# Reordering the second-layer tiles, issuing the scratch writes earlier, and moving the second dense layer and most of the output sum into the last block's contraction

A Trainium2 kernel in raw Bass, reviewed for correctness before it was run.

## The reference

~~~python
import numpy as np
import jax
import jax.numpy as jnp
def _softmax(x, axis=-1):
    return jax.nn.softmax(x, axis=axis)
def _gelu(x):
    return jax.nn.gelu(x, approximate=True)
def _silu(x):
    return jax.nn.silu(x)
def _sigmoid(x):
    return jax.nn.sigmoid(x)
def _layernorm(x, axis=-1, eps=1e-05):
    m = jnp.mean(x, axis=axis, keepdims=True)
    v = jnp.var(x, axis=axis, keepdims=True)
    return (x - m) / jnp.sqrt(v + eps)
def _scatter_add(tgt, idx, src, axis=0):
    return tgt.at[idx].add(src)
def _segment_sum(src, seg, n):
    return jax.ops.segment_sum(src, seg, n)
kernel_name = 'mk_rec_standalone_d1_rec_r8_c05700'
def setup_inputs(seed: int=0):
    np.random.seed(seed)
    _w = jnp.asarray
    def _rec_inputs():
        import jax
        import jax.numpy as jnp
        _rk = jax.random.key(seed)
        r_feat_index = jnp.stack([jax.random.randint(jax.random.fold_in(jax.random.fold_in(_rk, 1), 0), (512,), 128, 999854, jnp.int32), jax.random.randint(jax.random.fold_in(jax.random.fold_in(_rk, 1), 1), (512,), 18, 999393, jnp.int32), jax.random.randint(jax.random.fold_in(jax.random.fold_in(_rk, 1), 2), (512,), 148, 999903, jnp.int32), jax.random.randint(jax.random.fold_in(jax.random.fold_in(_rk, 1), 3), (512,), 200, 999311, jnp.int32), jax.random.randint(jax.random.fold_in(jax.random.fold_in(_rk, 1), 4), (512,), 1, 999794, jnp.int32), jax.random.randint(jax.random.fold_in(jax.random.fold_in(_rk, 1), 5), (512,), 64, 999412, jnp.int32), jax.random.randint(jax.random.fold_in(jax.random.fold_in(_rk, 1), 6), (512,), 6, 999510, jnp.int32), jax.random.randint(jax.random.fold_in(jax.random.fold_in(_rk, 1), 7), (512,), 200, 999878, jnp.int32), jax.random.randint(jax.random.fold_in(jax.random.fold_in(_rk, 1), 8), (512,), 81, 999921, jnp.int32), jax.random.randint(jax.random.fold_in(jax.random.fold_in(_rk, 1), 9), (512,), 341, 999959, jnp.int32), jax.random.randint(jax.random.fold_in(jax.random.fold_in(_rk, 1), 10), (512,), 145, 999174, jnp.int32), jax.random.randint(jax.random.fold_in(jax.random.fold_in(_rk, 1), 11), (512,), 403, 999909, jnp.int32), jax.random.randint(jax.random.fold_in(jax.random.fold_in(_rk, 1), 12), (512,), 92, 999937, jnp.int32), jax.random.randint(jax.random.fold_in(jax.random.fold_in(_rk, 1), 13), (512,), 679, 999945, jnp.int32), jax.random.randint(jax.random.fold_in(jax.random.fold_in(_rk, 1), 14), (512,), 3, 999785, jnp.int32), jax.random.randint(jax.random.fold_in(jax.random.fold_in(_rk, 1), 15), (512,), 62, 999689, jnp.int32), jax.random.randint(jax.random.fold_in(jax.random.fold_in(_rk, 1), 16), (512,), 71, 999716, jnp.int32), jax.random.randint(jax.random.fold_in(jax.random.fold_in(_rk, 1), 17), (512,), 441, 999883, jnp.int32), jax.random.randint(jax.random.fold_in(jax.random.fold_in(_rk, 1), 18), (512,), 978, 999449, jnp.int32), jax.random.randint(jax.random.fold_in(jax.random.fold_in(_rk, 1), 19), (512,), 23, 999437, jnp.int32), jax.random.randint(jax.random.fold_in(jax.random.fold_in(_rk, 1), 20), (512,), 49, 999715, jnp.int32), jax.random.randint(jax.random.fold_in(jax.random.fold_in(_rk, 1), 21), (512,), 158, 999991, jnp.int32), jax.random.randint(jax.random.fold_in(jax.random.fold_in(_rk, 1), 22), (512,), 11, 999779, jnp.int32), jax.random.randint(jax.random.fold_in(jax.random.fold_in(_rk, 1), 23), (512,), 436, 999500, jnp.int32), jax.random.randint(jax.random.fold_in(jax.random.fold_in(_rk, 1), 24), (512,), 29, 999811, jnp.int32), jax.random.randint(jax.random.fold_in(jax.random.fold_in(_rk, 1), 25), (512,), 21, 124982, jnp.int32), jax.random.randint(jax.random.fold_in(jax.random.fold_in(_rk, 1), 26), (512,), 39, 999483, jnp.int32), jax.random.randint(jax.random.fold_in(jax.random.fold_in(_rk, 1), 27), (512,), 131, 999906, jnp.int32), jax.random.randint(jax.random.fold_in(jax.random.fold_in(_rk, 1), 28), (512,), 232, 999509, jnp.int32), jax.random.randint(jax.random.fold_in(jax.random.fold_in(_rk, 1), 29), (512,), 30, 998972, jnp.int32), jax.random.randint(jax.random.fold_in(jax.random.fold_in(_rk, 1), 30), (512,), 39, 124968, jnp.int32), jax.random.randint(jax.random.fold_in(jax.random.fold_in(_rk, 1), 31), (512,), 275, 999919, jnp.int32), jax.random.randint(jax.random.fold_in(jax.random.fold_in(_rk, 1), 32), (512,), 28, 999409, jnp.int32), jax.random.randint(jax.random.fold_in(jax.random.fold_in(_rk, 1), 33), (512,), 171, 999881, jnp.int32), jax.random.randint(jax.random.fold_in(jax.random.fold_in(_rk, 1), 34), (512,), 363, 999826, jnp.int32), jax.random.randint(jax.random.fold_in(jax.random.fold_in(_rk, 1), 35), (512,), 135, 999604, jnp.int32), jax.random.randint(jax.random.fold_in(jax.random.fold_in(_rk, 1), 36), (512,), 276, 999885, jnp.int32), jax.random.randint(jax.random.fold_in(jax.random.fold_in(_rk, 1), 37), (512,), 444, 999830, jnp.int32), jax.random.randint(jax.random.fold_in(jax.random.fold_in(_rk, 1), 38), (512,), 42, 999317, jnp.int32)], axis=1)
        return r_feat_index
    r_feat_index = _rec_inputs()
    def _L0_rec_setup():
        import jax, jax.numpy as jnp
        import numpy as np
        B, F, D = (512, 39, 16)
        V = 125000
        H1, H2 = (128, 128)
        INPUT_DIM = F * D
        FC_DIM = H1 // 2 + H2
        DEEP = [400, 400]
        BN_EPS = 1e-05
        def _bn(x, g, b):
            m = x.mean(axis=0)
            v = x.var(axis=0)
            return g * (x - m) * jax.lax.rsqrt(v + BN_EPS) + b
        key = jax.random.key(seed)
        ks = jax.random.split(key, 16)
        xav = lambda k, shp: jax.random.normal(k, shp, jnp.float32) * np.sqrt(2.0 / (shp[0] + shp[-1]))
        return {'feat_index': jax.random.randint(ks[0], (B, F), 0, V), 'feat_value': jax.random.uniform(ks[1], (B, F), jnp.float32), 'emb_table': xav(ks[2], (V, D)), 'linear_w': xav(ks[3], (INPUT_DIM, 1)), 'linear_b': jnp.zeros((1,), jnp.float32), 'conv_w1': xav(ks[4], (H1, F, F)), 'conv_b1': jnp.zeros((H1,), jnp.float32), 'conv_w2': xav(ks[5], (H2, H1 // 2, F)), 'conv_b2': jnp.zeros((H2,), jnp.float32), 'deep_w1': xav(ks[6], (INPUT_DIM, DEEP[0])), 'deep_b1': jnp.zeros((DEEP[0],), jnp.float32), 'bn_g1': jnp.ones((DEEP[0],), jnp.float32), 'bn_b1': jnp.zeros((DEEP[0],), jnp.float32), 'deep_w2': xav(ks[7], (DEEP[0], DEEP[1])), 'deep_b2': jnp.zeros((DEEP[1],), jnp.float32), 'bn_g2': jnp.ones((DEEP[1],), jnp.float32), 'bn_b2': jnpp if False else jnp.zeros((DEEP[1],), jnp.float32), 'out_w': xav(ks[8], (1 + FC_DIM + DEEP[1], 1)), 'out_b': jnp.zeros((1,), jnp.float32)}
    _L0_rec_all = _L0_rec_setup()
    _L0_rec_in = {k: v for k, v in _L0_rec_all.items() if k in ('feat_value', 'emb_table', 'linear_w', 'linear_b', 'conv_w1', 'conv_b1', 'conv_w2', 'conv_b2', 'deep_w1', 'deep_b1', 'bn_g1', 'bn_b1', 'deep_w2', 'deep_b2', 'bn_g2', 'bn_b2', 'out_w', 'out_b')}
    del _L0_rec_all
    return {'r_feat_index': r_feat_index, 'L0_rec_feat_value': _L0_rec_in['feat_value'], 'L0_rec_emb_table': _L0_rec_in['emb_table'], 'L0_rec_linear_w': _L0_rec_in['linear_w'], 'L0_rec_linear_b': _L0_rec_in['linear_b'], 'L0_rec_conv_w1': _L0_rec_in['conv_w1'], 'L0_rec_conv_b1': _L0_rec_in['conv_b1'], 'L0_rec_conv_w2': _L0_rec_in['conv_w2'], 'L0_rec_conv_b2': _L0_rec_in['conv_b2'], 'L0_rec_deep_w1': _L0_rec_in['deep_w1'], 'L0_rec_deep_b1': _L0_rec_in['deep_b1'], 'L0_rec_bn_g1': _L0_rec_in['bn_g1'], 'L0_rec_bn_b1': _L0_rec_in['bn_b1'], 'L0_rec_deep_w2': _L0_rec_in['deep_w2'], 'L0_rec_deep_b2': _L0_rec_in['deep_b2'], 'L0_rec_bn_g2': _L0_rec_in['bn_g2'], 'L0_rec_bn_b2': _L0_rec_in['bn_b2'], 'L0_rec_out_w': _L0_rec_in['out_w'], 'L0_rec_out_b': _L0_rec_in['out_b']}
def reference(r_feat_index, L0_rec_feat_value, L0_rec_emb_table, L0_rec_linear_w, L0_rec_linear_b, L0_rec_conv_w1, L0_rec_conv_b1, L0_rec_conv_w2, L0_rec_conv_b2, L0_rec_deep_w1, L0_rec_deep_b1, L0_rec_bn_g1, L0_rec_bn_b1, L0_rec_deep_w2, L0_rec_deep_b2, L0_rec_bn_g2, L0_rec_bn_b2, L0_rec_out_w, L0_rec_out_b):
    import jax
    import jax.numpy as jnp
    def _L0_rec_ref(feat_index, feat_value, emb_table, linear_w, linear_b, conv_w1, conv_b1, conv_w2, conv_b2, deep_w1, deep_b1, bn_g1, bn_b1, deep_w2, deep_b2, bn_g2, bn_b2, out_w, out_b):
        import jax, jax.numpy as jnp
        import numpy as np
        B, F, D = (512, 39, 16)
        V = 125000
        H1, H2 = (128, 128)
        INPUT_DIM = F * D
        FC_DIM = H1 // 2 + H2
        DEEP = [400, 400]
        BN_EPS = 1e-05
        def _bn(x, g, b):
            m = x.mean(axis=0)
            v = x.var(axis=0)
            return g * (x - m) * jax.lax.rsqrt(v + BN_EPS) + b
        e = emb_table[feat_index]
        flat = e.reshape(e.shape[0], -1)
        linear_part = flat @ linear_w + linear_b
        x0 = e
        h1 = jax.nn.relu(jnp.einsum('bhd,bmd,ohm->bod', x0, x0, conv_w1) + conv_b1[None, :, None])
        nxt, hi1 = jnp.split(h1, 2, axis=1)
        h2 = jax.nn.relu(jnp.einsum('bhd,bmd,ohm->bod', nxt, x0, conv_w2) + conv_b2[None, :, None])
        res = jnp.concatenate([hi1, h2], axis=1).sum(axis=2)
        y = jax.nn.relu(_bn(flat @ deep_w1 + deep_b1, bn_g1, bn_b1))
        y = jax.nn.relu(_bn(y @ deep_w2 + deep_b2, bn_g2, bn_b2))
        cat = jnp.concatenate([linear_part, res, y], axis=1)
        return cat @ out_w + out_b
    y = _L0_rec_ref(r_feat_index, L0_rec_feat_value, L0_rec_emb_table, L0_rec_linear_w, L0_rec_linear_b, L0_rec_conv_w1, L0_rec_conv_b1, L0_rec_conv_w2, L0_rec_conv_b2, L0_rec_deep_w1, L0_rec_deep_b1, L0_rec_bn_g1, L0_rec_bn_b1, L0_rec_deep_w2, L0_rec_deep_b2, L0_rec_bn_g2, L0_rec_bn_b2, L0_rec_out_w, L0_rec_out_b)
    return y
_drawn_inputs = setup_inputs
def setup_inputs(seed=0):
    import zlib
    import numpy as np
    out = dict(_drawn_inputs(seed))
    spreads = {'L0_rec_conv_b1': (0.0, 0.1),
     'L0_rec_conv_b2': (0.0, 0.1),
     'L0_rec_deep_b1': (0.0, 2.0),
     'L0_rec_bn_g1': (1.0, 0.2),
     'L0_rec_bn_b1': (0.0, 0.1),
     'L0_rec_deep_b2': (0.0, 2.0),
     'L0_rec_bn_g2': (1.0, 0.2),
     'L0_rec_bn_b2': (0.0, 0.1)}
    factors = {'L0_rec_linear_w': 200.0, 'L0_rec_conv_w1': 200.0, 'L0_rec_conv_w2': 8.0}
    for name, (base, spread) in spreads.items():
        noise = np.random.default_rng([zlib.crc32(name.encode()), seed]).standard_normal(out[name].shape)
        drawn = base * np.exp(spread * noise) if base else spread * noise
        out[name] = jnp.asarray(drawn.astype(out[name].dtype))
    for name, factor in factors.items():
        out[name] = (out[name] * factor).astype(out[name].dtype)
    return out
~~~

## The kernel before

This version passed the check below.

~~~python
import concourse.bass as bass
from concourse import mybir
from contextlib import ExitStack
BATCH, FIELDS, DIM, VOCAB = 512, 39, 16, 125000
H1, H2 = 128, 128
NEXT = H1 // 2
HIDDEN = 400
FLAT = FIELDS * DIM
BN_EPS = 1e-5
ROWS = 64
BLOCKS = BATCH // ROWS
TOK = DIM * ROWS
BANK = 512
CHUNKS = TOK // BANK
HALF_F = (FIELDS + 1) // 2
FLAT_FIELDS = [7, 7, 6]
FLAT_ROWS = [DIM * n for n in FLAT_FIELDS]
FLAT_TILES = [(q, half, DIM * min(n, FIELDS - HALF_F * half - 7 * q))
              for half in range(2) for q, n in enumerate(FLAT_FIELDS)]
OFFSETS = [[3 * t + 1, 3 * t + 2, 3 * t + 3] for t in range(6)] + [[0, 19]]
L1_TILES = len(OFFSETS)
L2_PAIRS = FIELDS // 2
TAIL = L2_PAIRS
L2_ORDER = [TAIL] + list(range(L2_PAIRS))
L2_TILES = len(L2_ORDER)
PER_STEP = L1_TILES + L2_TILES
RING = 9
SPLIT_RING = 7
L1_SPLIT = [1, 3, 5]
L2_SPLIT = [TAIL, 0, 2, 4, 6, 8, 10, 12, 14, 16, 18]
POOL_LOW = {1: [1, 5], 2: [2, 6, 10, 14, 18]}
LAST_WHOLE = {1: [0, 6], 2: [5, 11, 17]}
LAST_POOL_LOW = {1: [1, 3, 5], 2: [0, 2, 4, 6, 8, 10, 12, 14, 16]}
SPLITS_PER_STEP = len(L1_SPLIT) + len(L2_SPLIT)
assert PER_STEP % RING == 0 and SPLITS_PER_STEP % SPLIT_RING == 0
L1_SEQ = [(1, t) for t in range(L1_TILES)]
L2_SEQ = [(2, t) for t in L2_ORDER]
SEQ = L1_SEQ + L2_SEQ + L1_SEQ + (L1_SEQ + L2_SEQ) * (BLOCKS - 2) + L2_SEQ
HID_K = 100
HID_T = HIDDEN // HID_K
def first_of_l1(j):
    return [0, PER_STEP][j] if j < 2 else PER_STEP + L1_TILES + PER_STEP * (j - 2)
def first_of_l2(j):
    return L1_TILES if j == 0 else first_of_l1(j + 1) + (L1_TILES if j < BLOCKS - 1 else 0)
def is_split(s):
    layer, t = SEQ[s]
    if s >= first_of_l1(BLOCKS - 1):
        return t not in LAST_WHOLE[layer]
    return t in (L1_SPLIT if layer == 1 else L2_SPLIT)
def rows_of(tile):
    layer, t = tile
    return FIELDS * len(OFFSETS[t]) if layer == 1 else NEXT if t == TAIL else 128
def splits_before(s):
    return sum(is_split(r) for r in range(s))
def on_pool(s):
    layer, t = SEQ[s]
    if s >= first_of_l1(BLOCKS - 1):
        return t in LAST_POOL_LOW[layer]
    return s >= PER_STEP and t in POOL_LOW[layer]
def loads_landed(s):
    return 16 * (s // RING + 1)
def build(nc, idx, emb, lin_w, lin_b, w1a, w1b, b1, w2, b2, dw1, db1, g1, be1, dw2, db2, g2, be2,
          ow_lin, ow_hi, ow_h2, ow_y, ob, out):
    F32, F32R, I32 = mybir.dt.float32, mybir.dt.float32r, mybir.dt.int32
    ALU, ACT, AX = mybir.AluOpType, mybir.ActivationFunctionType, mybir.AxisListType
    xs = nc.dram_tensor("xs_scratch", [BLOCKS * 2 * FIELDS, TOK], F32).ap()
    def xs_rows(row, groups, group_stride, n, row_stride):
        return bass.AP(xs.tensor, row * TOK, [[group_stride * TOK, groups], [row_stride * TOK, n], [1, TOK]])
    ctx = ExitStack()
    with ctx:
        def sb(name, shape, dt=F32):
            return ctx.enter_context(nc.sbuf_tensor(name, shape, dt))
        def ps(name, shape, dt=F32):
            return ctx.enter_context(nc.psum_tensor(name, shape, dt))
        def sem(name):
            return ctx.enter_context(nc.semaphore(name))
        idx_raw = sb("idx_raw", [128, BLOCKS, HALF_F], I32)
        idx_wrap = sb("idx_wrap", [128, BLOCKS, HALF_F], F32)
        idx_all = sb("idx_all", [128, BLOCKS, HALF_F], I32)
        idx_cur = sb("idx_cur", [128, HALF_F], I32)
        G = sb("G", [128, HALF_F * DIM])
        ident = sb("ident", [128, 128])
        flatT = sb("flatT", [FLAT_ROWS[0], len(FLAT_FIELDS), 2, BATCH])
        xT = sb("xT", [FLAT_ROWS[0], len(FLAT_FIELDS), 2, ROWS])
        ring = sb("ring", [128, RING, TOK])
        zh = sb("zh", [128, SPLIT_RING, TOK], F32R)
        zl = sb("zl", [128, SPLIT_RING, TOK], F32R)
        xa = sb("xa", [3 * FIELDS, TOK])
        hi = sb("hi", [128, TOK])
        h2s = sb("h2s", [128, TOK])
        hi_sum = sb("hi_sum", [128, BATCH])
        h2_sum = sb("h2_sum", [128, BATCH])
        w1s = sb("w1s", [3 * FIELDS, L1_TILES, H1])
        w1b_sb = sb("w1b_sb", [3 * FIELDS, L1_TILES, H1])
        w2s = sb("w2s", [128, L2_TILES, H2])
        w1h = sb("w1h", [3 * FIELDS, L1_TILES, H1], F32R)
        w1l = sb("w1l", [3 * FIELDS, L1_TILES, H1], F32R)
        w2h = sb("w2h", [128, L2_TILES, H2], F32R)
        w2l = sb("w2l", [128, L2_TILES, H2], F32R)
        b1_sb = sb("b1_sb", [H1, 1])
        b1_dup = sb("b1_dup", [128, 1])
        b2_sb = sb("b2_sb", [H2, 1])
        dw1_sb = sb("dw1_sb", [FLAT_ROWS[0], len(FLAT_TILES), HIDDEN + 1])
        dw2_sb = sb("dw2_sb", [HID_K, HID_T, HIDDEN])
        vec = sb("vec", [HID_K, 6, HID_T])
        lb_sb = sb("lb_sb", [HID_K + 1, 1])
        pre = sb("pre", [HID_K, HID_T, BATCH])
        act = sb("act", [HID_K + 1, HID_T, BATCH])
        stats = sb("stats", [HID_K, HID_T, 6])
        mv = sb("mv", [HID_K, HID_T, 2])
        bn = sb("bn", [HID_K, 8, HID_T])
        scale = sb("scale", [HID_K, 2, HID_T])
        shift = sb("shift", [HID_K, 2, HID_T])
        ow_hi_sb = sb("ow_hi_sb", [128, 1])
        ow_h2_sb = sb("ow_h2_sb", [H2, 1])
        ow_y_sb = sb("ow_y_sb", [HID_K + 1, HID_T])
        ob_sb = sb("ob_sb", [1, 1])
        res = sb("res", [1, BATCH])
        p_h1 = ps("p_h1", [H1, TOK])
        p_h2 = ps("p_h2", [H2, TOK])
        p_n = ps("p_n", [128, TOK])
        p_t = ps("p_t", [128, BANK])
        p_e = ps("p_e", [128, BANK])
        p_d = [p_t, p_e]
        s_idx = sem("s_idx")
        s_clamp = sem("s_clamp")
        s_w = sem("s_w")
        s_small = sem("s_small")
        s_ident = sem("s_ident")
        s_cur = sem("s_cur")
        s_gather = sem("s_gather")
        s_zero = sem("s_zero")
        s_sym = sem("s_sym")
        s_wh = sem("s_wh")
        s_wl = sem("s_wl")
        s_tp = sem("s_tp")
        s_te = sem("s_te")
        s_xs = sem("s_xs")
        s_load = [sem(f"s_load{r}") for r in range(RING)]
        s_xa = sem("s_xa")
        s_xa_free = sem("s_xa_free")
        s_z = sem("s_z")
        s_zh = sem("s_zh")
        s_free = [sem(f"s_free{r}") for r in range(RING)]
        s_parts = sem("s_parts")
        s_n = sem("s_n")
        s_n_free = sem("s_n_free")
        s_x = sem("s_x")
        s_l1 = sem("s_l1")
        s_l2 = sem("s_l2")
        s_hi = sem("s_hi")
        s_hi_sum = sem("s_hi_sum")
        s_h2 = sem("s_h2")
        s_h2_sum = sem("s_h2_sum")
        s_dp = sem("s_dp")
        s_pre = sem("s_pre")
        s_bn = sem("s_bn")
        s_eps = sem("s_eps")
        s_root = sem("s_root")
        s_coef = sem("s_coef")
        s_act = sem("s_act")
        s_lin = sem("s_lin")
        s_acc = sem("s_acc")
        s_res = sem("s_res")
        s_out = sem("s_out")
        s_past = sem("s_past")
        def own_wait(eng, semaphore, value):
            eng.wait_ge(semaphore, value)
            eng.sem_inc(s_past, 1)
        block = ctx.enter_context(nc.Block())
        weight_parts = [(w1h[:, 0:6, :], w1l[:, 0:6, :], w1s[:, 0:6, :]),
                        (w1h[0:78, 6, :], w1l[0:78, 6, :], w1s[0:78, 6, :]),
                        (w2h[:, :, :], w2l[:, :, :], w2s[:, :, :])]
        XS_PARTS = [[(0, None, 7), (1, None, 7), (2, 0, 6), (2, 1, 5)], [(0, 0, 7), (1, 0, 7), (2, 0, 5)]]
        XS_WRITES = sum(map(len, XS_PARTS))
        XS_AT = 17
        SMALL = 16 * (4 + 2 * len(FLAT_TILES) + 1 + 6 + 6)
        LAG = 6
        T_AT = 6
        T0_AT = 10
        GATHERS_AHEAD, GATHERS_L1 = 12, 18
        LOW_BEHIND = 2
        H1_SUM = 3
        H2_OUT, H2_SUM = 2, 6
        DEEP1_AT = (0, 3, 6, 9)
        DEEP2_AT = (7, 9, 11, 13)
        def steps(eng, step):
            with eng.Fori(0, BLOCKS - 4) as k:
                step(1, k)
            for j in range(BLOCKS - 3, BLOCKS):
                step(j, 0)
        @block.sync
        def _(sp):
            sp.dma_start(idx_raw[:, :, :], idx).then_inc(s_idx, 16)
            sp.dma_start(w1s[:, 0:6, :], w1a[:, 0:6, :]).then_inc(s_w, 16)
            sp.dma_start(w1s[0:78, 6, :], w1a[0:78, 6, :]).then_inc(s_w, 16)
            sp.dma_start(w1b_sb[:, 0:6, :], w1b[:, 0:6, :]).then_inc(s_w, 16)
            sp.dma_start(w1b_sb[FIELDS:2 * FIELDS, 6, :], w1b[FIELDS:2 * FIELDS, 6, :]).then_inc(s_w, 16)
            sp.dma_start(w2s[:, 0:L2_PAIRS, :], w2[0:128 * L2_PAIRS, :].rearrange("(t p) o -> p t o", p=128)).then_inc(s_w, 16)
            for half in range(2):
                sp.dma_start(w2s[NEXT * half:NEXT * (half + 1), TAIL, :], w2[128 * L2_PAIRS:, :]).then_inc(s_w, 16)
            sp.dma_start(b1_sb[:, :], b1).then_inc(s_small, 16)
            for half in range(2):
                sp.dma_start(b1_dup[NEXT * half:NEXT * (half + 1), :], b1[0:NEXT, :]).then_inc(s_small, 16)
            sp.dma_start(b2_sb[:, :], b2).then_inc(s_small, 16)
            row = 0
            for n, (_, _, r) in enumerate(FLAT_TILES):
                sp.dma_start(dw1_sb[0:r, n, 0:HIDDEN], dw1[row:row + r, :]).then_inc(s_small, 16)
                sp.dma_start(dw1_sb[0:r, n, HIDDEN:], lin_w[row:row + r, :]).then_inc(s_small, 16)
                row += r
            sp.dma_start(dw2_sb[:, :, :], dw2.rearrange("(t p) o -> p t o", p=HID_K)).then_inc(s_small, 16)
            for n, v in enumerate((db1, g1, be1, db2, g2, be2)):
                sp.dma_start(vec[:, n, :], v).then_inc(s_small, 16)
            sp.wait_ge(s_zero, 2)
            for dst, src in ((lb_sb[HID_K:, :], lin_b), (ow_y_sb[HID_K:, HID_T - 1:], ow_lin),
                             (ow_y_sb[0:HID_K, :], ow_y), (ow_h2_sb[:, :], ow_h2), (ob_sb[:, :], ob)):
                sp.dma_start(dst, src).then_inc(s_small, 16)
            sp.dma_start(ow_hi_sb[NEXT:128, :], ow_hi).then_inc(s_small, 16)
            def write_scratch(j, k):
                own_wait(sp, s_x, len(FLAT_ROWS) * (j + 1) + len(FLAT_ROWS) * k)
                for copy in range(2):
                    for q, half, fields in XS_PARTS[copy]:
                        halves = 2 if half is None else 1
                        half = half or 0
                        row = (j + k) * 2 * FIELDS + FIELDS * copy + 7 * q + HALF_F * half
                        dst = bass.AP(xs.tensor, row * TOK, [[ROWS, DIM * fields], [HALF_F * TOK, halves], [1, ROWS]])
                        sp.dma_start(dst, xT[0:DIM * fields, q, half:half + halves, :]).then_inc(s_xs, 16)
            def load_tiles(j, k, layer, scratch_at=None, scratch_j=None):
                row = (j + k) * 2 * FIELDS
                if layer == 1:
                    own_wait(sp, s_xs, 16 * XS_WRITES * (j + 1 + k))
                    own_wait(sp, s_xa_free, j + 1 + k)
                    sp.dma_start(xa[:, :], xs_rows(row, 3, 0, FIELDS, 1)).then_inc(s_xa, 16)
                seq0 = first_of_l1(j) if layer == 1 else first_of_l2(j)
                for n, (_, t) in enumerate(L1_SEQ if layer == 1 else L2_SEQ):
                    s = seq0 + n
                    slot = s % RING
                    if s >= RING:
                        own_wait(sp, s_free[slot], s // RING + PER_STEP // RING * k)
                    if layer == 1:
                        offs = OFFSETS[t]
                        rows = xs_rows(row + offs[0], len(offs), offs[1] - offs[0], FIELDS, 1)
                    else:
                        rows = xs_rows(row + 2 * t, 1 if t == TAIL else 2, 1, NEXT, 0)
                    sp.dma_start(ring[0:rows_of((layer, t)), slot, :], rows).then_inc(s_load[slot], 16)
                    if n == scratch_at and scratch_j is not None:
                        write_scratch(scratch_j, k)
            write_scratch(0, 0)
            load_tiles(0, 0, 1)
            load_tiles(0, 0, 2, L2_TILES - 1, 1)
            load_tiles(1, 0, 1)
            write_scratch(2, 0)
            def step(j, k):
                if j + 1 < BLOCKS:
                    load_tiles(j + 1, k, 1)
                load_tiles(j, k, 2, XS_AT, j + 2 if j < BLOCKS - 2 else None)
            steps(sp, step)
            sp.wait_ge(s_res, 1)
            sp.dma_start(out.rearrange("b o -> o b"), res[:, :]).then_inc(s_out, 16)
            sp.wait_ge(s_out, 16)
        @block.gpsimd
        def _(pool):
            def indices(j, k):
                if j:
                    own_wait(pool, s_tp, j + k)
                nc.gpsimd.tensor_copy(idx_cur[:, :], idx_all[:, bass.ds(j + k, 1), :].rearrange("p a f -> p (a f)")).then_inc(s_cur, 1)
                own_wait(pool, s_cur, j + 1 + k)
            def gather(fields):
                for f in fields:
                    nc.gpsimd.indirect_dma_start(
                        G[:, DIM * f:DIM * (f + 1)], None, emb[:, :],
                        bass.IndirectOffsetOnAxis(idx_cur[:, f:f + 1], 0)).then_inc(s_gather, 16)
            def low_part(s, k):
                q = splits_before(s)
                own_wait(pool, s_zh, q + 1 + SPLITS_PER_STEP * k)
                slot, part, r = s % RING, q % SPLIT_RING, rows_of(SEQ[s])
                nc.gpsimd.tensor_tensor(zl[0:r, part, :], ring[0:r, slot, :],
                                        zh[0:r, part, :].bitcast(F32), ALU.subtract).then_inc(s_free[slot], 1)
            def low_parts(j, k, layer, lows, fields=()):
                seq0 = first_of_l1(j) if layer == 1 else first_of_l2(j)
                for m, t in enumerate(lows):
                    low_part(seq0 + (L1_SEQ if layer == 1 else L2_SEQ).index((layer, t)), k)
                    gather(fields[len(fields) * m // len(lows):len(fields) * (m + 1) // len(lows)])
            low1, low2 = POOL_LOW[1], POOL_LOW[2]
            all_fields = list(range(HALF_F))
            ahead, then, rest = all_fields[:GATHERS_AHEAD], all_fields[GATHERS_AHEAD:GATHERS_L1], all_fields[GATHERS_L1:]
            pool.wait_ge(s_clamp, 3)
            indices(0, 0)
            gather(range(HALF_F))
            nc.gpsimd.memset(ident[:, :], 0.0).then_inc(s_ident, 1)
            pool.wait_ge(s_ident, 1)
            nc.gpsimd.affine_select(out=ident[:, :], in_=ident[:, :], compare_op=ALU.not_equal, fill=1.0,
                                    base=0, pattern=[[-1, 128]], channel_multiplier=1).then_inc(s_ident, 1)
            indices(1, 0)
            gather(all_fields)
            indices(2, 0)
            gather(all_fields)
            indices(3, 0)
            gather(ahead[:4])
            low_parts(1, 0, 1, low1, ahead[4:])
            def step(j, k):
                if j >= BLOCKS - 2:
                    if j + 1 < BLOCKS:
                        low_parts(j + 1, k, 1, LAST_POOL_LOW[1])
                    low_parts(j, k, 2, LAST_POOL_LOW[2])
                    return
                low_parts(j + 1, k, 1, low1, then)
                late = j < BLOCKS - 3
                low_parts(j, k, 2, low2[:1], rest)
                low_parts(j, k, 2, low2[1:2])
                if late:
                    indices(j + 3, k)
                    gather(ahead[:3])
                low_parts(j, k, 2, low2[2:], ahead[3:] if late else [])
            steps(pool, step)
        @block.vector
        def _(dve):
            nc.vector.sem_inc(s_xa_free, 1)
            dve.wait_ge(s_idx, 16)
            nc.vector.tensor_scalar(idx_wrap[:, :, :], idx_raw[:, :, :], 0.0, float(VOCAB), ALU.is_lt, ALU.mult).then_inc(s_clamp, 1)
            dve.wait_ge(s_clamp, 1)
            nc.vector.tensor_tensor(idx_wrap[:, :, :], idx_wrap[:, :, :], idx_raw[:, :, :], ALU.add).then_inc(s_clamp, 1)
            dve.wait_ge(s_clamp, 2)
            nc.vector.tensor_scalar(idx_all[:, :, :], idx_wrap[:, :, :], 0.0, float(VOCAB - 1), ALU.max, ALU.min).then_inc(s_clamp, 1)
            nc.vector.memset(w1b_sb[0:FIELDS, 6, :], 0.0).then_inc(s_zero, 1)
            nc.vector.memset(lb_sb[96:, :], 0.0).then_inc(s_zero, 1)
            dve.wait_ge(s_zero, 2)
            dve.wait_ge(s_w, 7 * 16)
            nc.vector.tensor_tensor(w1s[:, 0:6, :], w1s[:, 0:6, :], w1b_sb[:, 0:6, :], ALU.add).then_inc(s_sym, 1)
            nc.vector.tensor_tensor(w1s[0:78, 6, :], w1s[0:78, 6, :], w1b_sb[0:78, 6, :], ALU.add).then_inc(s_sym, 1)
            dve.wait_ge(s_wh, 1)
            dve.wait_ge(s_sym, 2)
            for high, low, whole in weight_parts:
                last = nc.vector.tensor_tensor(low, whole, high.bitcast(F32), ALU.subtract)
            last.then_inc(s_wl, 1)
            def low_part(s, k):
                q = splits_before(s)
                dve.wait_ge(s_zh, q + 1 + SPLITS_PER_STEP * k)
                slot, part, r = s % RING, q % SPLIT_RING, rows_of(SEQ[s])
                if SEQ[s] == (2, TAIL):
                    nc.vector.tensor_tensor(zh[NEXT:128, part, :], ring[0:NEXT, slot, :],
                                            zh[0:NEXT, part, :].bitcast(F32), ALU.subtract).then_inc(s_free[slot], 1)
                else:
                    nc.vector.tensor_tensor(zl[0:r, part, :], ring[0:r, slot, :],
                                            zh[0:r, part, :].bitcast(F32), ALU.subtract).then_inc(s_free[slot], 1)
            def products(j, k, layer, extras=()):
                if layer == 1:
                    dve.wait_ge(s_xa, 16 * (j + 1) + 16 * k)
                else:
                    dve.wait_ge(s_n, j + 1 + k)
                seq0 = first_of_l1(j) if layer == 1 else first_of_l2(j)
                tiles = L1_SEQ if layer == 1 else L2_SEQ
                for n, tile in enumerate(tiles):
                    s = seq0 + n
                    slot, r = s % RING, rows_of(tile)
                    dve.wait_ge(s_load[slot], loads_landed(s) + 16 * PER_STEP // RING * k)
                    by = (xa if layer == 1 else p_n)[0:r, :]
                    nc.vector.tensor_tensor(ring[0:r, slot, :], by, ring[0:r, slot, :], ALU.mult).then_inc(s_z, 1)
                    if n >= LOW_BEHIND and is_split(s - LOW_BEHIND) and not on_pool(s - LOW_BEHIND):
                        low_part(s - LOW_BEHIND, k)
                    for work in [w for at, w in extras if at == n]:
                        work()
                for s in range(seq0 + len(tiles) - LOW_BEHIND, seq0 + len(tiles)):
                    if is_split(s) and not on_pool(s):
                        low_part(s, k)
                dve.wait_ge(s_z, seq0 + len(tiles) + PER_STEP * k)
                nc.vector.sem_inc(s_xa_free if layer == 1 else s_n_free, 1)
            def sum_d(dst, src, j, k):
                return nc.vector.tensor_reduce(dst[:, bass.ds(ROWS * j + ROWS * k, ROWS)],
                                               src.rearrange("p (d b) -> p b d", d=DIM), AX.X, ALU.add)
            def sum_h2(j, k):
                dve.wait_ge(s_h2, j + 1 + k)
                sum_d(h2_sum[:, :], h2s[:, :], j, k).then_inc(s_h2_sum, 1)
            def sum_hi(j, k):
                dve.wait_ge(s_hi, j + 1 + k)
                sum_d(hi_sum[NEXT:128, :], hi[NEXT:128, :], j, k).then_inc(s_hi_sum, 1)
            count = [0]
            def chain(ins):
                count[0] += 1
                ins.then_inc(s_bn, 1)
                dve.wait_ge(s_bn, count[0])
            def statistics(layer, t):
                dve.wait_ge(s_pre, layer * HID_T + t + 1)
                chain(nc.vector.bn_stats(stats[:, t, :], pre[:, t, :]))
                chain(nc.vector.bn_aggr(mv[:, t, :], stats[:, t, :]))
            def add_eps(layer):
                nc.vector.tensor_scalar(bn[:, 0, :], mv[:, :, 1], BN_EPS, None, ALU.add).then_inc(s_eps, 1)
            def coefficients(layer):
                dve.wait_ge(s_root, layer + 1)
                chain(nc.vector.reciprocal(bn[:, 2, :], bn[:, 1, :]))
                chain(nc.vector.tensor_tensor(bn[:, 3, :], bn[:, 0, :], bn[:, 2, :], ALU.mult))
                chain(nc.vector.tensor_tensor(bn[:, 4, :], bn[:, 3, :], bn[:, 1, :], ALU.add))
                chain(nc.vector.tensor_scalar(bn[:, 5, :], bn[:, 4, :], 0.5, None, ALU.mult))
                chain(nc.vector.reciprocal(bn[:, 6, :], bn[:, 5, :]))
                chain(nc.vector.tensor_tensor(scale[:, layer, :], bn[:, 6, :], vec[:, 3 * layer + 1, :], ALU.mult))
                chain(nc.vector.tensor_tensor(bn[:, 7, :], mv[:, :, 0], scale[:, layer, :], ALU.mult))
                nc.vector.tensor_tensor(shift[:, layer, :], vec[:, 3 * layer + 2, :], bn[:, 7, :], ALU.subtract).then_inc(s_coef, 1)
            products(0, 0, 1)
            products(0, 0, 2, [(H1_SUM, lambda: sum_hi(0, 0))])
            products(1, 0, 1)
            def step(j, k):
                if j + 1 < BLOCKS:
                    products(j + 1, k, 1)
                extras = [(H2_SUM, lambda: sum_h2(j - 1, k)), (H1_SUM, lambda: sum_hi(j, k))]
                if j == BLOCKS - 2:
                    extras += [(n + LAG + 1, lambda t=t: statistics(0, t)) for t, n in enumerate(DEEP1_AT)]
                    extras += [(17, lambda: add_eps(0))]
                    extras += [(18, lambda: (dve.wait_ge(s_small, SMALL), coefficients(0)))]
                if j == BLOCKS - 1:
                    extras += [(n + LAG, lambda t=t: statistics(1, t)) for t, n in enumerate(DEEP2_AT[:-1])]
                products(j, k, 2, extras)
            steps(dve, step)
            statistics(1, HID_T - 1)
            add_eps(1)
            coefficients(1)
            sum_h2(BLOCKS - 1, 0)
        @block.tensor
        def _(pe):
            def transposes(j, k):
                own_wait(pe, s_gather, 16 * HALF_F * (j + 1 + k))
                if j:
                    own_wait(pe, s_te, j + k)
                for q, r in enumerate(FLAT_ROWS):
                    last = nc.tensor.transpose(p_t[0:r, 128 * q:128 * (q + 1)],
                                               G[:, FLAT_ROWS[0] * q:FLAT_ROWS[0] * q + r], ident[:, :])
                last.then_inc(s_tp, 1)
            def contract(j, k, layer, extras=()):
                acc = p_h1 if layer == 1 else p_h2
                seq0 = first_of_l1(j) if layer == 1 else first_of_l2(j)
                tiles = L1_SEQ if layer == 1 else L2_SEQ
                if j:
                    pe.wait_ge(s_hi if layer == 1 else s_h2, j + k)
                for n, tile in enumerate(tiles):
                    s = seq0 + n
                    t, slot, r = tile[1], s % RING, rows_of(tile)
                    first, final = n == 0, n == len(tiles) - 1
                    def mm(c, w, x, start=False, stop=False):
                        return nc.tensor.matmul(acc[:, BANK * c:BANK * (c + 1)], w, x[:, BANK * c:BANK * (c + 1)],
                                                start=start, stop=stop)
                    if not is_split(s):
                        pe.wait_ge(s_z, s + 1 + PER_STEP * k)
                        w = (w1s if layer == 1 else w2s)[0:r, t, :]
                        for c in range(CHUNKS):
                            last = mm(c, w, ring[0:r, slot, :], first, final)
                    else:
                        q = splits_before(s)
                        part = q % SPLIT_RING
                        wh, wl = ((w1h, w1l) if layer == 1 else (w2h, w2l))
                        wh, wl = wh[0:r, t, :], wl[0:r, t, :]
                        high, low = zh[0:r, part, :], zl[0:r, part, :]
                        if layer == 2 and t == TAIL:
                            wh, wl, high = w2h[:, t, :], w2l[:, t, :], zh[:, part, :]
                            pe.wait_ge(s_free[slot], s // RING + 1 + PER_STEP // RING * k)
                            for c in range(CHUNKS):
                                mm(c, wl, high, first)
                            for c in range(CHUNKS):
                                last = mm(c, wh, high, False, final)
                        else:
                            pe.wait_ge(s_zh, q + 1 + SPLITS_PER_STEP * k)
                            for c in range(CHUNKS):
                                mm(c, wl, high, first)
                            for c in range(CHUNKS):
                                mm(c, wh, high)
                            pe.wait_ge(s_free[slot], s // RING + 1 + PER_STEP // RING * k)
                            for c in range(CHUNKS):
                                last = mm(c, wh, low, False, final)
                    last.then_inc(s_parts if is_split(s) else s_free[slot], 1)
                    for work in [w for at, w in extras if at == n]:
                        work()
                if is_split(s):
                    own_wait(pe, s_parts, splits_before(s) + 1 + SPLITS_PER_STEP * k)
                else:
                    own_wait(pe, s_free[slot], s // RING + 1 + PER_STEP // RING * k)
                nc.tensor.sem_inc(s_l1 if layer == 1 else s_l2, 1)
            def deep(layer, t):
                n = layer * HID_T + t
                if n >= 2:
                    pe.wait_ge(s_pre, n - 1)
                if layer == 0:
                    if t == 0:
                        pe.wait_ge(s_te, BLOCKS)
                        pe.wait_ge(s_small, SMALL)
                    parts = [(dw1_sb[0:r, c, :], flatT[0:r, q, half, :]) for c, (q, half, r) in enumerate(FLAT_TILES)]
                else:
                    if t == 0:
                        pe.wait_ge(s_act, HID_T)
                    parts = [(dw2_sb[:, c, :], act[0:HID_K, c, :]) for c in range(HID_T)]
                end = HID_K * (t + 1) + (1 if layer == 0 and t == HID_T - 1 else 0)
                for c, (w, x) in enumerate(parts):
                    last = nc.tensor.matmul(p_d[n % 2][0:end - HID_K * t, :], w[:, HID_K * t:end], x,
                                            start=c == 0, stop=c == len(parts) - 1)
                last.then_inc(s_dp, 1)
            pe.wait_ge(s_ident, 2)
            transposes(0, 0)
            pe.wait_ge(s_wl, 1)
            contract(0, 0, 1)
            transposes(1, 0)
            contract(0, 0, 2, [(T0_AT, lambda: transposes(2, 0))])
            contract(1, 0, 1)
            def step(j, k):
                if j + 1 < BLOCKS:
                    contract(j + 1, k, 1)
                extras = []
                if j < BLOCKS - 2:
                    extras += [(T_AT, lambda: transposes(j + 2, k))]
                if j == BLOCKS - 2:
                    extras += [(n, lambda t=t: deep(0, t)) for t, n in enumerate(DEEP1_AT)]
                if j == BLOCKS - 1:
                    extras += [(n, lambda t=t: deep(1, t)) for t, n in enumerate(DEEP2_AT)]
                contract(j, k, 2, extras)
            steps(pe, step)
            total = p_h1[0:1, 0:BANK]
            pe.wait_ge(s_hi_sum, BLOCKS)
            nc.tensor.matmul(total, ow_hi_sb[NEXT:128, :], hi_sum[NEXT:128, :], start=True, stop=False)
            pe.wait_ge(s_act, 2 * HID_T)
            for t in range(HID_T):
                r = HID_K if t < HID_T - 1 else HID_K + 1
                nc.tensor.matmul(total, ow_y_sb[0:r, t:t + 1], act[0:r, t, :], start=False, stop=False)
            pe.wait_ge(s_h2_sum, BLOCKS)
            nc.tensor.matmul(total, ow_h2_sb[:, :], h2_sum[:, :], start=False, stop=True).then_inc(s_acc, 1)
        @block.scalar
        def _(sc):
            sc.wait_ge(s_sym, 2)
            for high, _, whole in weight_parts:
                last = nc.scalar.activation(high, whole, ACT.Copy)
            last.then_inc(s_wh, 1)
            def out_of_transposes(j, k):
                sc.wait_ge(s_tp, j + 1 + k)
                if j:
                    sc.wait_ge(s_xs, 16 * XS_WRITES * j + 16 * XS_WRITES * k)
                for q, r in enumerate(FLAT_ROWS):
                    nc.scalar.activation(xT[0:r, q, :, :].rearrange("p a b -> p (a b)"), p_t[0:r, 128 * q:128 * (q + 1)],
                                         ACT.Copy).then_inc(s_x, 1)
                for q, r in enumerate(FLAT_ROWS):
                    last = nc.scalar.activation(flatT[0:r, q, :, bass.ds(ROWS * j + ROWS * k, ROWS)],
                                                p_t[0:r, 128 * q:128 * (q + 1)].rearrange("p (a b) -> p a b", a=2), ACT.Copy)
                last.then_inc(s_te, 1)
            def high_parts(j, k, layer, extras=()):
                seq0 = first_of_l1(j) if layer == 1 else first_of_l2(j)
                for n, tile in enumerate(L1_SEQ if layer == 1 else L2_SEQ):
                    s = seq0 + n
                    if is_split(s):
                        q = splits_before(s)
                        sc.wait_ge(s_z, s + 1 + PER_STEP * k)
                        if q >= SPLIT_RING:
                            sc.wait_ge(s_parts, q - SPLIT_RING + 1 + SPLITS_PER_STEP * k)
                        r = rows_of(tile)
                        nc.scalar.activation(zh[0:r, q % SPLIT_RING, :], ring[0:r, s % RING, :], ACT.Copy).then_inc(s_zh, 1)
                    for work in [w for at, w in extras if at == n]:
                        work()
            def out_of_l1(j, k):
                sc.wait_ge(s_l1, j + 1 + k)
                if j:
                    sc.wait_ge(s_n_free, j + k)
                for half in range(2):
                    last = nc.scalar.activation(p_n[NEXT * half:NEXT * (half + 1), :], p_h1[0:NEXT, :], ACT.Relu,
                                                bias=b1_dup[NEXT * half:NEXT * (half + 1), :])
                last.then_inc(s_n, 1)
                if j:
                    sc.wait_ge(s_hi_sum, j + k)
                nc.scalar.activation(hi[NEXT:128, :], p_h1[NEXT:128, :], ACT.Relu, bias=b1_sb[NEXT:128, :]).then_inc(s_hi, 1)
            def out_of_l2(j, k):
                sc.wait_ge(s_l2, j + 1 + k)
                if j:
                    sc.wait_ge(s_h2_sum, j + k)
                nc.scalar.activation(h2s[:, :], p_h2[:, :], ACT.Relu, bias=b2_sb[:, :]).then_inc(s_h2, 1)
            def deep_bias(layer, t):
                n = layer * HID_T + t
                sc.wait_ge(s_dp, n + 1)
                if layer:
                    sc.wait_ge(s_act, HID_T)
                nc.scalar.activation(pre[:, t, :], p_d[n % 2][0:HID_K, :], ACT.Identity, bias=vec[:, 3 * layer, t:t + 1]).then_inc(s_pre, 1)
                if layer == 0 and t == HID_T - 1:
                    nc.scalar.activation(act[96:HID_K + 1, t, :], p_d[n % 2][96:HID_K + 1, :], ACT.Identity,
                                         bias=lb_sb[96:, :]).then_inc(s_lin, 1)
            def deep_root(layer):
                sc.wait_ge(s_eps, layer + 1)
                nc.scalar.activation(bn[:, 1, :], bn[:, 0, :], ACT.Sqrt).then_inc(s_root, 1)
            def deep_act(layer):
                sc.wait_ge(s_coef, layer + 1)
                if layer:
                    sc.wait_ge(s_dp, 2 * HID_T)
                else:
                    sc.wait_ge(s_lin, 1)
                for t in range(HID_T):
                    nc.scalar.activation(act[0:HID_K, t, :], pre[:, t, :], ACT.Relu, bias=shift[:, layer, t:t + 1],
                                         scale=scale[:, layer, t:t + 1]).then_inc(s_act, 1)
            out_of_transposes(0, 0)
            high_parts(0, 0, 1)
            sc.wait_ge(s_small, SMALL)
            out_of_l1(0, 0)
            out_of_transposes(1, 0)
            high_parts(0, 0, 2, [(T0_AT + LAG, lambda: out_of_transposes(2, 0))])
            high_parts(1, 0, 1)
            def step(j, k):
                out_of_l1(j, k)
                extras = []
                if j + 1 < BLOCKS:
                    high_parts(j + 1, k, 1)
                extras += [(H2_OUT, lambda: out_of_l2(j - 1, k))]
                if j < BLOCKS - 2:
                    extras += [(T_AT + LAG, lambda: out_of_transposes(j + 2, k))]
                if j == BLOCKS - 2:
                    extras += [(n + LAG, lambda t=t: deep_bias(0, t)) for t, n in enumerate(DEEP1_AT)]
                    extras += [(17, lambda: deep_root(0))]
                    extras += [(18, lambda: deep_act(0))]
                if j == BLOCKS - 1:
                    extras += [(n + LAG, lambda t=t: deep_bias(1, t)) for t, n in enumerate(DEEP2_AT)]
                high_parts(j, k, 2, extras)
                if j == BLOCKS - 1:
                    deep_root(1)
                    deep_act(1)
                    out_of_l2(j, 0)
            steps(sc, step)
            sc.wait_ge(s_acc, 1)
            nc.scalar.activation(res[:, :], p_h1[0:1, 0:BANK], ACT.Identity, bias=ob_sb[:, :]).then_inc(s_res, 1)
def kernel(**inputs):
    import numpy as _np
    import concourse.bacc as _bacc
    from concourse import mybir as _mybir
    from concourse.bass_utils import run_bass_kernel_spmd as _run
    a = {k.replace("L0_rec_", ""): _np.asarray(v) for k, v in inputs.items()}
    w1 = a["conv_w1"]
    i = _np.arange(FIELDS)
    order = [k for tile in OFFSETS for k in tile]
    fwd = _np.concatenate([w1[:, i, (i + k) % FIELDS].T for k in order] + [w1[:, i, i].T])
    bwd = _np.concatenate([w1[:, (i + k) % FIELDS, i].T for k in order] + [w1[:, i, i].T])
    fields = _np.minimum(_np.arange(2 * HALF_F), FIELDS - 1).reshape(2, HALF_F)
    idx = a["r_feat_index"].reshape(BLOCKS, ROWS, FIELDS)[:, :, fields].transpose(2, 1, 0, 3).reshape(128, BLOCKS, HALF_F)
    def tiles(w):
        return w.reshape(L1_TILES, 3 * FIELDS, H1).transpose(1, 0, 2)
    def hidden(v):
        return v.reshape(HID_T, HID_K).T
    ow = a["out_w"]
    cuts = [0, 1, 1 + NEXT, 1 + NEXT + H2, 1 + NEXT + H2 + HIDDEN]
    ow_lin, ow_hi, ow_h2, ow_y = (ow[cuts[n]:cuts[n + 1]] for n in range(4))
    sent = {
        "idx": idx, "emb": a["emb_table"],
        "lin_w": a["linear_w"], "lin_b": a["linear_b"].reshape(1, 1),
        "w1a": tiles(fwd), "w1b": tiles(bwd), "b1": a["conv_b1"].reshape(H1, 1),
        "w2": a["conv_w2"].transpose(2, 1, 0).reshape(FIELDS * NEXT, H2), "b2": a["conv_b2"].reshape(H2, 1),
        "dw1": a["deep_w1"], "db1": hidden(a["deep_b1"]), "g1": hidden(a["bn_g1"]), "be1": hidden(a["bn_b1"]),
        "dw2": a["deep_w2"], "db2": hidden(a["deep_b2"]), "g2": hidden(a["bn_g2"]), "be2": hidden(a["bn_b2"]),
        "ow_lin": ow_lin, "ow_hi": ow_hi, "ow_h2": ow_h2, "ow_y": hidden(ow_y), "ob": a["out_b"].reshape(1, 1),
    }
    nc = _bacc.Bacc("TRN2", target_bir_lowering=False, num_devices=1)
    arrays, args = {}, []
    for name, v in sent.items():
        v = _np.ascontiguousarray(v)
        arrays[f"in_{name}"] = v
        args.append(nc.dram_tensor(f"in_{name}", v.shape, _mybir.dt.from_np(v.dtype), kind="ExternalInput").ap())
    out = nc.dram_tensor("out_y", (BATCH, 1), _mybir.dt.float32, kind="ExternalOutput").ap()
    build(nc, *args, out)
    r = _run(nc, [arrays], core_ids=[0])
    return r.results[0]["out_y"]
~~~

## The change

The change shortens the start and the end of the kernel. The second-layer tiles are reordered so that tile 1, a whole tile in normal steps, comes first instead of `TAIL`, and the scratch writes for blocks 1 and 2 are issued during block 0's second-layer loads. The second dense layer starts right after block 6's contraction. Its normalisation and all but the last matmul of the output sum then run inside block 7's contraction rather than after it.

~~~diff
--- before.py
+++ after.py
@@ -20,9 +20,9 @@
 OFFSETS = [[3 * t + 1, 3 * t + 2, 3 * t + 3] for t in range(6)] + [[0, 19]]
 L1_TILES = len(OFFSETS)
 L2_PAIRS = FIELDS // 2
 TAIL = L2_PAIRS
-L2_ORDER = [TAIL] + list(range(L2_PAIRS))
+L2_ORDER = [1, TAIL, 0] + [t for n in range(2, L2_PAIRS - 1, 2) for t in (n + 1, n)] + [L2_PAIRS - 1]
 L2_TILES = len(L2_ORDER)
 PER_STEP = L1_TILES + L2_TILES
 RING = 9
 SPLIT_RING = 7
@@ -182,9 +182,12 @@
         LOW_BEHIND = 2
         H1_SUM = 3
         H2_OUT, H2_SUM = 2, 6
         DEEP1_AT = (0, 3, 6, 9)
-        DEEP2_AT = (7, 9, 11, 13)
+        DEEP2_AT = (-1, -1, 2, 5)
+        DEEP2_OUT = (3, 4, 8, 11)
+        BN2_AT = 13
+        TOTAL_AT = 17
         def steps(eng, step):
             with eng.Fori(0, BLOCKS - 4) as k:
                 step(1, k)
             for j in range(BLOCKS - 3, BLOCKS):
@@ -224,9 +227,9 @@
                         half = half or 0
                         row = (j + k) * 2 * FIELDS + FIELDS * copy + 7 * q + HALF_F * half
                         dst = bass.AP(xs.tensor, row * TOK, [[ROWS, DIM * fields], [HALF_F * TOK, halves], [1, ROWS]])
                         sp.dma_start(dst, xT[0:DIM * fields, q, half:half + halves, :]).then_inc(s_xs, 16)
-            def load_tiles(j, k, layer, scratch_at=None, scratch_j=None):
+            def load_tiles(j, k, layer, writes={}):
                 row = (j + k) * 2 * FIELDS
                 if layer == 1:
                     own_wait(sp, s_xs, 16 * XS_WRITES * (j + 1 + k))
                     own_wait(sp, s_xa_free, j + 1 + k)
@@ -242,19 +245,18 @@
                         rows = xs_rows(row + offs[0], len(offs), offs[1] - offs[0], FIELDS, 1)
                     else:
                         rows = xs_rows(row + 2 * t, 1 if t == TAIL else 2, 1, NEXT, 0)
                     sp.dma_start(ring[0:rows_of((layer, t)), slot, :], rows).then_inc(s_load[slot], 16)
-                    if n == scratch_at and scratch_j is not None:
-                        write_scratch(scratch_j, k)
+                    if n in writes:
+                        write_scratch(writes[n], k)
             write_scratch(0, 0)
             load_tiles(0, 0, 1)
-            load_tiles(0, 0, 2, L2_TILES - 1, 1)
+            load_tiles(0, 0, 2, {6: 1, L2_TILES - 1: 2})
             load_tiles(1, 0, 1)
-            write_scratch(2, 0)
             def step(j, k):
                 if j + 1 < BLOCKS:
                     load_tiles(j + 1, k, 1)
-                load_tiles(j, k, 2, XS_AT, j + 2 if j < BLOCKS - 2 else None)
+                load_tiles(j, k, 2, {XS_AT: j + 2} if j < BLOCKS - 2 else {})
             steps(sp, step)
             sp.wait_ge(s_res, 1)
             sp.dma_start(out.rearrange("b o -> o b"), res[:, :]).then_inc(s_out, 16)
             sp.wait_ge(s_out, 16)
@@ -406,14 +408,12 @@
                     extras += [(n + LAG + 1, lambda t=t: statistics(0, t)) for t, n in enumerate(DEEP1_AT)]
                     extras += [(17, lambda: add_eps(0))]
                     extras += [(18, lambda: (dve.wait_ge(s_small, SMALL), coefficients(0)))]
                 if j == BLOCKS - 1:
-                    extras += [(n + LAG, lambda t=t: statistics(1, t)) for t, n in enumerate(DEEP2_AT[:-1])]
+                    extras += [(n + 1, lambda t=t: statistics(1, t)) for t, n in enumerate(DEEP2_OUT)]
+                    extras += [(BN2_AT, lambda: add_eps(1)), (BN2_AT + 1, lambda: coefficients(1))]
                 products(j, k, 2, extras)
             steps(dve, step)
-            statistics(1, HID_T - 1)
-            add_eps(1)
-            coefficients(1)
             sum_h2(BLOCKS - 1, 0)
         @block.tensor
         def _(pe):
             def transposes(j, k):
@@ -489,8 +489,16 @@
                 for c, (w, x) in enumerate(parts):
                     last = nc.tensor.matmul(p_d[n % 2][0:end - HID_K * t, :], w[:, HID_K * t:end], x,
                                             start=c == 0, stop=c == len(parts) - 1)
                 last.then_inc(s_dp, 1)
+            total = p_h1[0:1, 0:BANK]
+            def total_begin():
+                pe.wait_ge(s_hi_sum, BLOCKS)
+                nc.tensor.matmul(total, ow_hi_sb[NEXT:128, :], hi_sum[NEXT:128, :], start=True, stop=False)
+                pe.wait_ge(s_act, 2 * HID_T)
+                for t in range(HID_T):
+                    r = HID_K if t < HID_T - 1 else HID_K + 1
+                    nc.tensor.matmul(total, ow_y_sb[0:r, t:t + 1], act[0:r, t, :], start=False, stop=False)
             pe.wait_ge(s_ident, 2)
             transposes(0, 0)
             pe.wait_ge(s_wl, 1)
             contract(0, 0, 1)
@@ -505,18 +513,15 @@
                     extras += [(T_AT, lambda: transposes(j + 2, k))]
                 if j == BLOCKS - 2:
                     extras += [(n, lambda t=t: deep(0, t)) for t, n in enumerate(DEEP1_AT)]
                 if j == BLOCKS - 1:
-                    extras += [(n, lambda t=t: deep(1, t)) for t, n in enumerate(DEEP2_AT)]
+                    extras += [(n, lambda t=t: deep(1, t)) for t, n in enumerate(DEEP2_AT) if n >= 0]
+                    extras += [(TOTAL_AT, total_begin)]
                 contract(j, k, 2, extras)
+                if j == BLOCKS - 2:
+                    for t in [t for t, n in enumerate(DEEP2_AT) if n < 0]:
+                        deep(1, t)
             steps(pe, step)
-            total = p_h1[0:1, 0:BANK]
-            pe.wait_ge(s_hi_sum, BLOCKS)
-            nc.tensor.matmul(total, ow_hi_sb[NEXT:128, :], hi_sum[NEXT:128, :], start=True, stop=False)
-            pe.wait_ge(s_act, 2 * HID_T)
-            for t in range(HID_T):
-                r = HID_K if t < HID_T - 1 else HID_K + 1
-                nc.tensor.matmul(total, ow_y_sb[0:r, t:t + 1], act[0:r, t, :], start=False, stop=False)
             pe.wait_ge(s_h2_sum, BLOCKS)
             nc.tensor.matmul(total, ow_h2_sb[:, :], h2_sum[:, :], start=False, stop=True).then_inc(s_acc, 1)
         @block.scalar
         def _(sc):
@@ -604,13 +609,12 @@
                     extras += [(n + LAG, lambda t=t: deep_bias(0, t)) for t, n in enumerate(DEEP1_AT)]
                     extras += [(17, lambda: deep_root(0))]
                     extras += [(18, lambda: deep_act(0))]
                 if j == BLOCKS - 1:
-                    extras += [(n + LAG, lambda t=t: deep_bias(1, t)) for t, n in enumerate(DEEP2_AT)]
+                    extras += [(n, lambda t=t: deep_bias(1, t)) for t, n in enumerate(DEEP2_OUT)]
+                    extras += [(BN2_AT, lambda: deep_root(1)), (BN2_AT + 1, lambda: deep_act(1))]
                 high_parts(j, k, 2, extras)
                 if j == BLOCKS - 1:
-                    deep_root(1)
-                    deep_act(1)
                     out_of_l2(j, 0)
             steps(sc, step)
             sc.wait_ge(s_acc, 1)
             nc.scalar.activation(res[:, :], p_h1[0:1, 0:BANK], ACT.Identity, bias=ob_sb[:, :]).then_inc(s_res, 1)
~~~

## The check

The check is the build for the chip, then a run in the instruction-level simulator with its race detector on. The run must end, and the outputs must be finite and agree with the reference within bounds. The ways it can end:

A. it passes
B. a data race: two accesses to the same memory (SBUF, PSUM or DRAM) that nothing orders, a PSUM bank conflict among them
C. a semaphore race: a wait that different increments can meet, or an increment or clear that is not ordered with a wait and can change what the wait sees
D. deadlock or hang: instructions wait on each other for ever, whether the build finds the cycle, the simulator stops, or the run times out
E. NaN or inf turns up in an output or on the way
F. wrong values: finite, but they differ from the reference by more than the check allows
G. a read of memory that was never written or still holds another tile's data, or an access out of bounds
H. the build refuses the kernel: no space, an operand or instruction that the hardware rules do not allow, or a check of the builder such as low-precision accumulation
I. the chip stops the program with an error

## The review, before the run

**Tile order.** `L2_ORDER` becomes 1, 19, 0, 3, 2, 5, 4, …, 17, 16, 18: twenty entries, each tile once. The loader, products, high parts, low parts and contraction all take `t` from `L2_SEQ` or `SEQ`. Pool finds positions with `.index`, and its lists stay ascending: 2, 6, 10, 14, 18 sit at 4, 8, 12, 16, 19, and the last-block list sits at 2, 4, …, 18. The split set is unchanged, so a step still has 14 splits and 27 tiles, and the slot arithmetic in the loop holds.

**TAIL is no longer first.** Its matmuls now run with `first` false. Tile 1 at n=0 carries `start`, as a whole tile in normal steps and through `mm(c, wl, high, first)` in the last two. Tile 18 is always split and last, so `final` and the closing `own_wait(pe, s_parts, ...)` match. `zh[NEXT:128]` is written after `s_zh`, which follows ACT's `s_parts` wait.

**Ring.** Each use of a slot adds one to `s_free[slot]`, from PE for a whole tile or from the low part for a split one. The next load waits for it, so increments from different engines are ordered.

**Scratch writes.** Block 1's write after n=6 needs `s_x` ≥ 6. That needs block 0's first layer and `transposes(1, 0)`, neither of which depends on later loads. Block 2's write after n=19 needs ACT at n=16 and PE at n=10 of tiles already loaded.

The place deserving least trust is the wait `16 * XS_WRITES * (j + 1 + k)` = 224 in `load_tiles(1, 0, 1)`. It now runs with block 2's seven DMAs possibly in flight on the same `s_xs`. Those DMAs are issued only after `s_x` ≥ 9, and ACT adds 7 to 9 only after its own `sc.wait_ge(s_xs, ...)` for 224. The first 224 therefore come only from blocks 0 and 1. The same chain protects `xT`, and the DRAM rows of different blocks are disjoint.

**Dense PSUM.** `deep(1, 0)` (n=4) waits `s_pre` ≥ 3 and `s_act` ≥ 4. `deep(1, 1)` reuses `p_e`. Its linear-row read ended before `s_act` reached 4, because `deep_act(0)` waits `s_lin`. `deep(1, 2)` and `deep(1, 3)` wait `s_pre` ≥ 5 and 6.

**Cycles in block 7.**
- PE at n=2 waits for ACT n=3. That needs `s_dp` ≥ 5, given before the contraction starts, and the `s_h2` PE needs first comes from ACT n=2.
- PE at n=5 waits for ACT n=4.
- ACT n=8 and n=11 wait for PE n=2 and n=5.
- DVE statistics at 4, 5, 9, 12 follow the biases at 3, 4, 8, 11.
- `add_eps(1)` on DVE n=13, root on ACT n=13, coefficients on DVE n=14 and `deep_act(1)` on ACT n=14 form a straight chain. Each engine issues its tile work before its extra.
- PE at n=17 waits `s_act` ≥ 8. ACT n=14 needs split index 12−7=5, which is PE n=6, and DVE n=14 needs the slot PE freed at n=5. Nothing waits back on PE after 17.

**Output sum.** `total` is in `p_h1` bank 0 and the open contraction is in `p_h2`, so `start` clears nothing there. `s_hi_sum` ≥ 8 follows ACT's last `hi` read, and DVE had already waited `s_n` ≥ 8, so every `p_h1` read is finished. `hi_sum` is complete at that point. `act` is overwritten only after `s_dp` ≥ 8 and read only after `s_act` ≥ 8. Row 100 of `act` dates from `s_lin`. The last matmul still waits `s_h2_sum` ≥ 8.

**Normalisation buffers.** `pre`, `mv` and `bn` keep their program order and `chain` waits; `chain` counts in emission order. DVE's layer-0 reads precede `s_coef`, hence `s_act` and the layer-1 `s_pre`.

**Space and numerics.** There is no new buffer and the eight banks are unchanged. Only the order of summation in the second layer differs.

Chances: A 0.89, B 0.03, C 0.03, D 0.02, E 0.005, F 0.01, G 0.005, H 0.005, I 0.005.

Forecast: A

## The result

The version passed the check.

## Which parts matter

Each of these was run through the same check:

- the change without its part at lines 24 to 24 (from `L2_ORDER = [TAIL] + list(range(L2_PAIRS))`) of the kernel before: passed the check
- the change without its part at lines 509 to 612 (from `extras += [(n, lambda t=t: deep(1, t)) for t, n in enumerate(DEEP2_AT)`) of the kernel before: deadlocked ("DeadlockException: Deadlock detected! / simulate(): machine quiescent with 42 timeline(s) still parked — deadlock: /   core 0 I-1242: parked on SemWait { wait: SyncWait { sync_type: semaphore, id: 126, ant_name: Some("s_zh"), wait_mode: sem_ge_imm, wait_value: Some(115), wait_reg: None }, receive_overhead_ns: 8 }")

## Why

**The dense chain in block 7 decides it, and a partial run shows why.** In the new version `deep(1, 0)` and `deep(1, 1)` are issued after block 6's contraction by `for t in [t for t, n in enumerate(DEEP2_AT) if n < 0]`. PE therefore issues the matmuls that bring `s_dp` to 6 before those of block 7's second layer.
- ACT's `deep_bias(1, 0)` at n=3 waits `s_dp` ≥ 5 and raises `s_pre` to 5.
- PE's `deep(1, 2)` at n=2 waits for that 5.
- Apart from that, ACT up to n=3 needs DVE's products up to n=3 and counts that do not depend on PE's work in block 7's second layer.

So nothing closes a circle.

**The partial run removes the PE and ACT part but keeps `DEEP2_AT = (-1, -1, 2, 5)`.** PE's extras are chosen by `if at == n`, and n is never -1, so the first two dense parts are never issued. `s_dp` stays at 4.
- PE issues the matmuls of n=2 in block 7, then enters `deep(1, 2)` and waits `s_pre` ≥ 5. Its own `s_dp` increment comes after that wait.
- ACT passes n=4, then enters `deep_bias(1, 0)` at n = -1 + 6 = 5 and waits `s_dp` ≥ 5. Its `s_pre` increment comes after that wait, and the high part of n=6 comes later still.

PE and ACT hold each other. By reading, this run holds a second circle too: DVE's `coefficients(1)` at n=14 waits for `s_root`, which the old ACT code gives after its last high part.

**The printed wait fits this count.** The splits before block 7's second layer are 3 + 11 + 3 + 5·14 + 5 + 17 = 109. Tiles n=0 to 4 are splits 109 to 113, n=5 (tile 5) is whole, and n=6 (tile 4) is split 114, whose `s_zh` wait is 115. Tile 4 is in `LAST_POOL_LOW[2]`. PE also has a wait of 115 for this tile, but it is held at n=2, so by this reading the parked wait is Pool's. Pool is a victim behind ACT.

**The tile order does not decide it.** With `L2_ORDER` left as before, the check still passes. In both orders n=0 carries `start` and tile 18 is last and split, and each engine takes its tiles from the sequence or finds them in it.

**Output sum.** `total_begin` at PE n=17 waits `s_act` ≥ 8, from ACT n=14.
- ACT n=14 is split index 12 of its layer, so it needs the parts of index 5, which is PE n=6.
- DVE n=14 needs the slot PE freed at n=5.

By this count, `TOTAL_AT` of 5 or less would have hung (not run). The `start=True` falls in bank 0 of `p_h1`, while the open contraction is in `p_h2`. The Trainium skill's page "PSUM — Partial Sum Buffer" limits the clearing to the output's own bank. ACT's reads of `p_h1` are over: `sum_hi` waited `s_hi` ≥ 8, and DVE had waited `s_n` ≥ 8 before it.

**Overwrites.** `deep_act(1)` replaces `act` only after `sc.wait_ge(s_dp, 2 * HID_T)`, so all the layer-1 matmuls have read it. `deep(1, 1)` reuses `p_e`. Its linear row was read before `s_act` reached 4, because `deep_act(0)` waits `s_lin`, and PE waited for that 4 in `deep(1, 0)`.

**Scratch writes.** `load_tiles(1, 0, 1)` waits `s_xs` ≥ 16·7·2 = 224 after block 2's DMAs have been issued on the same semaphore. Those DMAs wait `s_x` ≥ 9, and ACT raises `s_x` past 6 only after its own wait for 224. Only blocks 0 and 1 can therefore supply the first 224. Without ACT's wait, block 2's increments could have met it early (not run).

**Not settled.** No run isolates the scratch writes, the DVE part or `TOTAL_AT`. No run gives a time, so whether the kernel became faster is open.

## On a chip

The waits fix the order of the moved dense work but not its duration: the Trainium skill's page "ScalarE: Activation LUTs" gives about 2.7 µs for each switch of table set, and the second `ACT.Sqrt` now stands inside block 7's ACT stream. The same page puts relu, copy and identity in every set, so whether a switch falls there is not shown. Whether the new placement shortens a run on a chip, and whether the float32r products round there as in the simulator, rests on nothing shown.

## The review in hindsight

The forecast of A was right. The deciding step was "PE at n=2 waits for ACT n=3. That needs `s_dp` ≥ 5, given before the contraction starts". The partial run takes away that early supply, together with the new ACT placement, and the kernel deadlocks. The review's list of waits per engine and per n is the method that also explains that deadlock.

The review gave its least trust to the 224 wait on `s_xs`. It closed that place properly, by showing that ACT's own wait for 224 precedes the increments that let block 2's DMAs start. Neither partial run touches it, so they neither support nor weaken that choice.

Its finding that the reordered tiles are safe agrees with the run of the whole change, which passed; the old order passes as well. No real flaw was found in the steps that carry the forecast.

## What to carry to other kernels

When work is moved between places in several engines' streams, list for each engine the tile at which it waits and the tile at which it signals, and check that no engine waits for a count whose supply depends, directly or through other engines, on a signal that comes later in its own stream. Where a schedule table holds a marker such as -1, check that some code really issues those entries: the run that kept the table without that code deadlocked. The wait a deadlock message prints may belong to a victim, so turn its value back into a tile and follow the chain to the engines that hold each other.
